# A change to a kernel

A Trainium2 kernel in raw Bass. Each change is traced through the code before it is run; then its result is given, and at the end why.

## The inputs

The reference program's inputs, by name, type and shape:

~~~text
L0_attn_hidden: float32 [4, 1024, 128]
L0_attn_Wk: float32 [32, 128]
L0_attn_Wv: float32 [32, 128]
L0_attn_Wq: float32 [32, 128]
L0_attn_Wo: float32 [128, 32]
L0_attn_ckw: float32 [32, 4]
L0_attn_ckb: float32 [32]
L0_attn_cvw: float32 [32, 4]
L0_attn_cvb: float32 [32]
L0_attn_cqw: float32 [32, 4]
L0_attn_cqb: float32 [32]
L0_attn_mW1: float32 [32, 32]
L0_attn_mW2: float32 [32, 32]
L0_attn_aW: float32 [32, 128]
L0_attn_ab: float32 [32]
L0_attn_eW: float32 [32, 128]
L0_attn_eb: float32 [32]
L0_attn_tW: float32 [32, 128]
L0_attn_tb: float32 [32]
L0_attn_norm_g: float32 [128]
L0_attn_gW: float32 [128, 128]
L0_attn_gb: float32 [128]
L0_ffn_Wqkv: float32 [6, 128, 3072]
L0_ffn_q_scale: float32 [6, 64]
L0_ffn_k_scale: float32 [6, 64]
L0_ffn_Wo: float32 [6, 1024, 128]
L0_ffn_ln_g: float32 [6, 128]
L0_ffn_ln_b: float32 [6, 128]
L0_ffn_W1: float32 [6, 128, 682]
L0_ffn_b1: float32 [6, 682]
L0_ffn_W2: float32 [6, 341, 128]
L0_ffn_b2: float32 [6, 128]
~~~

## The kernel

This version passes the check below. Parts that the changes do not touch are left out, as marked.

~~~python
from contextlib import ExitStack
import numpy as np
import concourse.bass as bass
from concourse import mybir
ALU = mybir.AluOpType
ACT = mybir.ActivationFunctionType
AX = mybir.AxisListType
F32 = mybir.dt.float32
BF16 = mybir.dt.bfloat16
P = 128
LN_EXP = "natural_log_exp_and_others"
SIGMOID = "sigmoid_and_others"
GELU = "gelu_and_others"
def transformer(nc, x_mid, Wqkv, q_scale, k_scale, Wo, ln_g, ln_b, W1, b1, W2, b2,
                rotary, masks, ident_in, center_in, out, DEPTH=6):
    DIM = Wqkv.shape[1]
    INNER = Wo.shape[1]
    DH = q_scale.shape[1]
    HEADS = INNER // DH
    PAIRS = HEADS // 2
    HALF = DH // 2
    B = 4
    WIN = P // B
    NW = x_mid.shape[1] // DIM
    S = NW * WIN
    HC = W2.shape[2] // DIM
    LAYERS = DEPTH
    TILES = LAYERS * NW
# ... lines 29 to 31 left out
    with ExitStack() as ctx:
        def sb(name, shape, dt=F32):
            return ctx.enter_context(nc.sbuf_tensor(name, shape, dt))
        def sem(name):
            return nc.alloc_semaphore(name)
        XS = sb("XS", [P, B, S + 1])
# ... lines 38 to 40 left out
        wo = sb("wo", [P, 2, PAIRS * DIM])
# ... lines 42 to 46 left out
        ident = sb("ident", [P, P])
# ... lines 48 to 50 left out
        maskb = sb("maskb", [P, 3 * PAIRS * 2 * WIN], BF16)
        R0 = ctx.enter_context(nc.psum_tensor("R0", [P, 1024], F32))
        R2 = ctx.enter_context(nc.psum_tensor("R2", [P, 1024], F32))
        R4 = ctx.enter_context(nc.psum_tensor("R4", [P, 1024], F32))
# ... lines 55 to 66 left out
def prep(nc, e):
    (XS, MS, w1, b1c, b2c, qks, ident, ones, identb, maskb, R0, R2, b6) = (e[k] for k in (
        "XS", "MS", "w1", "b1c", "b2c", "qks", "ident", "ones", "identb", "maskb", "R0", "R2", "b6"))
    DIM, DH, HALF, NW, HC, LAYERS, PAIRS, WIN, B = (e[k] for k in ("DIM", "DH", "HALF", "NW", "HC", "LAYERS", "PAIRS", "WIN", "B"))
# ... lines 71 to 73 left out
    with ExitStack() as ctx:
        def sb(name, shape, dt=F32):
            return ctx.enter_context(nc.sbuf_tensor(name, shape, dt))
# ... lines 77 to 89 left out
        banks = [R0[:, 0:512], R0[:, 512:1024], R2[:, 0:512], R2[:, 512:1024]]
        @block.tensor
        def _(pe):
            pe.wait_ge(s_in, 16 * 7)
            for g in range(GROUPS):
# ... lines 95 to 97 left out
                for j in range(G):
                    w = G * g + j
                    mm = pe.transpose(banks[g % 4][:, j * P:(j + 1) * P], X[:, w * DIM:(w + 1) * DIM], ident[:, :])
# ... lines 101 to 110 left out
        def _(act):
            for g in range(GROUPS):
                act.wait_ge(t_mm, g + 1)
                dst = XS[64:128, :, g * G * WIN + 1:(g + 1) * G * WIN + 1].rearrange("p b (w i) -> p w b i", w=G)
                act.activation(dst, spread(banks[g % 4], slice(64, 128), g), ACT.Copy).then_inc(t_up, 1)
# ... lines 116 to 123 left out
        def _(dve):
            dve.memset(XS[64:128, :, 0:1], 0.0)
            dve.memset(MS[64:128, :, 0:1], 0.0)
            for g in range(GROUPS):
                dve.wait_ge(t_mm, g + 1)
                dst = XS[0:64, :, g * G * WIN:(g + 1) * G * WIN].rearrange("p b (w i) -> p w b i", w=G)
                dve.tensor_copy(dst, spread(banks[g % 4], slice(0, 64), g)).then_inc(t_lo, 1)
            dve.wait_ge(s_in, 16 * 7)
            dve.tensor_copy(identb[:, :], ident[:, :])
            dve.tensor_copy(maskb[:, :].rearrange("p (m c k) -> p m c k", m=3, c=PAIRS),
                            maskf[:, :, :].unsqueeze(2).to_broadcast([P, 3, PAIRS, 2 * WIN]))
# ... lines 135 to 139 left out
def loads(nc, e, d):
    tab, wqkv, wo, w1, w2, b2c, qks, ident, center = (e[k] for k in (
        "tab", "wqkv", "wo", "w1", "w2", "b2c", "qks", "ident", "center"))
    DIM, DH, HALF, LAYERS = (e[k] for k in ("DIM", "DH", "HALF", "LAYERS"))
    X, lng, lnb, b1r, maskf, x_in, s_in, w1_in, m_in = (d[k] for k in (
        "X", "lng", "lnb", "b1r", "maskf", "x_in", "s_in", "w1_in", "m_in"))
    with ExitStack() as ctx:
        block = ctx.enter_context(nc.Block())
        @block.sync
        def _(sp):
            sp.dma_start(X[:, :], e["x_mid"]).then_inc(x_in, 16)
            sp.dma_start(ident[:, :], e["ident_in"]).then_inc(s_in, 16)
# ... lines 152 to 172 left out
def layer_norm(nc, e, X, resid, tag):
    DIM, NW = e["DIM"], e["NW"]
# ... lines 175 to 177 left out
    with ExitStack() as ctx:
        def sb(name, shape, dt=F32):
            return ctx.enter_context(nc.sbuf_tensor(name, shape, dt))
# ... lines 181 to 263 left out
        if resid is None and e["x_ready"] is not None:
            @block.gpsimd
            def _(pool):
                pool.wait_ge(done, GROUPS)
                pool.sem_inc(e["x_ready"], NW)
def finish(nc, e):
    XS, ident, R0, R2 = (e[k] for k in ("XS", "ident", "R0", "R2"))
    DIM, NW, WIN = (e[k] for k in ("DIM", "NW", "WIN"))
    G = 4
    GROUPS = NW // G
    with ExitStack() as ctx:
        X = ctx.enter_context(nc.sbuf_tensor("X", [P, NW * DIM], F32))
        x_tile = ctx.enter_context(nc.sbuf_tensor("x_tile", [P, 2, P], F32))
        gathered = nc.alloc_semaphore("f_gathered")
        t_mm = nc.alloc_semaphore("f_mm")
        t_ev = nc.alloc_semaphore("f_ev")
        banks = [R0[:, 0:512], R0[:, 512:1024], R2[:, 0:512], R2[:, 512:1024]]
        with nc.Block() as block:
            @block.vector
            def _(dve):
                for w in range(NW):
                    if w >= 2:
                        dve.wait_ge(t_mm, w - 1)
                    xv = x_tile[:, w % 2, :].rearrange("p (b i) -> p b i", i=WIN)
                    dve.tensor_copy(xv[0:64], lower(XS, w)).then_inc(gathered, 1)
                    dve.tensor_copy(xv[64:128], upper(XS, w)).then_inc(gathered, 1)
            @block.tensor
            def _(pe):
                for w in range(NW):
                    g, j = w // G, w % G
                    if j == 0 and g >= 4:
                        pe.wait_ge(t_ev, g - 3)
                    pe.wait_ge(gathered, 2 * w + 2)
                    pe.transpose(banks[g % 4][:, j * P:(j + 1) * P], x_tile[:, w % 2, :], ident[:, :]).then_inc(t_mm, 1)
            @block.scalar
            def _(act):
                for g in range(GROUPS):
                    act.wait_ge(t_mm, G * (g + 1))
                    act.activation(X[:, g * G * DIM:(g + 1) * G * DIM], banks[g % 4][:, :], ACT.Copy).then_inc(t_ev, 1)
        layer_norm(nc, dict(DIM=DIM, NW=NW, out=e["out"], x_ready=None), X, e["x_mid"], "last")
def stream(nc, e):
    (XS, MS, tab, wqkv, wo, w1, w2, b1c, b2c, qks, ident, center, ones, identb, maskb, R0, R2, R4, b6, b7) = (e[k] for k in (
        "XS", "MS", "tab", "wqkv", "wo", "w1", "w2", "b1c", "b2c", "qks", "ident", "center", "ones", "identb", "maskb",
        "R0", "R2", "R4", "b6", "b7"))
    DIM, DH, HALF, NW, HC, LAYERS, PAIRS, WIN, HEADS, INNER, TILES, B = (e[k] for k in (
        "DIM", "DH", "HALF", "NW", "HC", "LAYERS", "PAIRS", "WIN", "HEADS", "INNER", "TILES", "B"))
    QKS, SHIFT = e["QKS"], e["LOG2_SHIFT"]
    wqkv_in, wo_in = e["wqkv_in"], e["wo_in"]
    K2 = 2 * WIN
    HS = PAIRS * K2
    PEEL = 6
    with ExitStack() as ctx:
        def sb(name, shape, dt=F32):
            return ctx.enter_context(nc.sbuf_tensor(name, shape, dt))
        x_tile = sb("xt", [P, 2, P])
        q_squares = sb("q_squares", [P, INNER])
        k_squares = sb("k_squares", [P, INNER])
        q_sums = sb("q_sums", [P, HEADS, 2])
        k_sums = sb("k_sums", [P, HEADS, 2])
        q_clamped = sb("q_clamped", [P, HEADS])
        k_clamped = sb("k_clamped", [P, HEADS])
        q_log = sb("q_log", [P, HEADS])
        k_log = sb("k_log", [P, HEADS])
        q_rnorm = sb("q_rnorm", [P, HEADS])
        k_rnorm = sb("k_rnorm", [P, HEADS])
        normed_q = sb("normed_q", [P, INNER])
        normed_k = sb("normed_k", [P, INNER])
        rotated_q = sb("rotated_q", [P, INNER])
        rotated_k = sb("rotated_k", [P, INNER])
        scaled_tables = sb("scaled_tables", [P, 4 * DH])
        queries_t = sb("queries_t", [P, PAIRS, P])
        keys_t = sb("keys_t", [P, 2, PAIRS, P])
        row_max = sb("row_max", [P, 2, PAIRS])
        probs = sb("probs", [P, PAIRS, 2, K2])
        prob_sum = sb("prob_sum", [P, HEADS])
        inv_prob_sum = sb("inv_prob_sum", [P, HEADS])
        probs_t = sb("probs_t", [P, PAIRS, P])
        values_raw = sb("values_raw", [P, 2, 2, PAIRS * DH])
        values_ring = sb("values_ring", [P, B, PAIRS * DH])
        attn_out = sb("attn_out", [P, INNER])
        attn_out_t = sb("attn_out_t", [P, PAIRS, P])
        centred_squares = sb("centred_squares", [P, P])
        log_var = sb("log_var", [P, P])
        rstd = sb("rstd", [P, P])
        normed_mid = sb("normed_mid", [P, P])
        gate_gelu = sb("gate_gelu", [P, HC, P])
        activated = sb("activated", [P, HC, P])
        eps = sb("eps", [P, 1])
        norm_shift = sb("norm_shift", [P, 1])
        names = ("buffers_cleared keys_cleared weights_ready x_copied x_ready queries_made keys_made values_made "
                 "q_squared k_squared q_summed k_summed q_sums_clamped k_sums_clamped q_logged k_logged "
                 "q_rnorm_ready k_rnorm_ready q_normed k_normed tables_scaled q_sin k_sin q_cos k_cos "
                 "q_rotated k_rotated q_transposed k_transposed q_in_sbuf k_in_sbuf scores_made row_maxima "
                 "maxima_subtracted exps_made exp_sums sums_inverted probs_transposed probs_in_sbuf "
                 "values_in_sbuf values_by_key attn_issued attn_made attn_normed attn_transposed attn_in_sbuf attn_projected "
                 "mid_added mid_centred mid_squared variance_made variance_logged rstd_ready mid_normed "
                 "gate_made gelu_made hidden_made activations_made ffn_projected").split()
        s = {n: nc.alloc_semaphore("s_" + n) for n in names}
        block = ctx.enter_context(nc.Block())
        Q4 = lambda t: t.rearrange("p (h s d) -> p h s d", s=2, d=HALF)
        swapped = lambda t: Q4(t)[:, :, ::-1, :]
        heads = lambda t: t.rearrange("p (h d) -> p h d", d=DH)
        flat = lambda t: t.rearrange("p c k -> p (c k)")
        tokens = lambda t: t.rearrange("p (b i) -> p b i", i=WIN)
        def table(i):
            return scaled_tables[:, i * DH:(i + 1) * DH].rearrange("p (s d) -> p s d", s=2).unsqueeze(1).to_broadcast([P, HEADS, 2, HALF])
        def drive(eng, body):
            for l in range(LAYERS):
                for n in range(l * NW, l * NW + PEEL):
                    body(n, n % 2)
                with eng.Fori(l * NW + PEEL, (l + 1) * NW - 1, 2) as n:
                    body(n, 0, l)
                    body(n + 1, 1, l)
            for n in range(TILES, TILES + PEEL):
                body(n, n % 2)
        def layer(t, l):
            return t // NW if l is None else l
        def window(t, l):
            return t % NW if l is None else t - l * NW
        def here(t, l):
            return l is not None or 0 <= t < TILES
        def wait(eng, name, t, l):
            if l is not None or t >= 0:
                eng.wait_ge(s[name], t + 1)
        @block.tensor
        def _(pe):
            def project(n, par, l, part, region, sig):
                for h in range(2):
                    o = part * INNER + 512 * h
                    mm = pe.matmul(region[:, 512 * h:512 * h + 512], x_tile[:, par, :], wqkv[:, layer(n, l) % 2, o:o + 512],
# ... lines 394 to 401 stand in the diff
                    if l is None and n % NW == 0:
                        pe.wait_ge(s["weights_ready"], n // NW + 1)
                    wait(pe, "x_copied", n, l)
                    wait(pe, "attn_normed", n - 3, l)
                    if not here(n - 3, l):
                        wait(pe, "q_normed", n - 1, l)
                    project(n, par, l, 0, R4, "queries_made")
                if here(n - 3, l):
                    wait(pe, "attn_normed", n - 3, l)
                    if here(n - 1, l):
                        wait(pe, "values_in_sbuf", n - 1, l)
                    else:
                        wait(pe, "attn_in_sbuf", n - 4, l)
                    transposes(R2, attn_out, "attn_transposed")
                if here(n - 5, l):
                    wait(pe, "activations_made", n - 5, l)
                    for c in range(HC):
                        mm = pe.matmul(b7[:, 384:512], w2[:, layer(n - 5, l), c * DIM:(c + 1) * DIM], activated[:, c, :],
                                       start=(c == 0), stop=(c == HC - 1))
                    mm.then_inc(s["ffn_projected"], 1)
                if here(n - 1, l):
                    wait(pe, "q_rotated", n - 1, l)
                    wait(pe, "variance_logged", n - 4, l)
                    if not here(n - 4, l):
                        wait(pe, "maxima_subtracted", n - 2, l)
                    transposes(R0, rotated_q, "q_transposed")
                if here(n, l):
                    wait(pe, "attn_in_sbuf", n - 3, l)
                    if not here(n - 3, l):
                        wait(pe, "values_in_sbuf", n - 1, l)
                    project(n, par, l, 1, R2, "keys_made")
                if here(n - 3, l):
                    wait(pe, "attn_in_sbuf", n - 3, l)
                    wait(pe, "mid_normed", n - 4, l)
                    for p in range(PAIRS):
                        mm = pe.matmul(b6[:, 0:P], wo[:, layer(n - 3, l) % 2, p * DIM:(p + 1) * DIM], attn_out_t[:, p, :],
                                       start=(p == 0), stop=(p == PAIRS - 1))
                    mm.then_inc(s["attn_projected"], 1)
                if here(n - 1, l):
                    wait(pe, "k_rotated", n - 1, l)
                    wait(pe, "q_in_sbuf", n - 1, l)
                    transposes(R0, rotated_k, "k_transposed")
                if here(n - 4, l):
                    wait(pe, "mid_normed", n - 4, l)
                    wait(pe, "x_ready", n - 5, l)
                    for c in range(HC):
                        mm = pe.matmul(b7[:, c * P:(c + 1) * P], w1[:, layer(n - 4, l), (HC + c) * P:(HC + c + 1) * P], normed_mid[:, :],
                                       start=True, stop=True)
                    mm.then_inc(s["gate_made"], 1)
                if here(n - 2, l):
                    wait(pe, "exps_made", n - 2, l)
                    if here(n, l):
                        wait(pe, "q_normed", n, l)
                    else:
                        wait(pe, "attn_normed", n - 3, l)
                    transposes(R4, probs[:, :, :, :].rearrange("p c a k -> p (c a k)"), "probs_transposed")
                if here(n - 1, l):
                    wait(pe, "k_in_sbuf", n - 1, l)
                    if l is None and (n - 1) % NW == 0:
                        pe.wait_ge(s["keys_cleared"], (n - 1) // NW + 1)
                    m = 2 - par if l is not None or (n - 1) % NW else 0
                    for a in range(2):
                        pe.matmul(R0[:, a * HS:(a + 1) * HS], identb[:, :], maskb[:, m * HS:(m + 1) * HS],
                                  start=True, stop=False, skip_group_check=True)
                    for p in range(PAIRS):
                        for a in range(2):
                            q = slice(64 * a, 64 * a + 64)
                            for b in range(B):
                                t = slice(b * WIN, (b + 1) * WIN)
                                mm = pe.matmul(R0[t, a * HS + p * K2:a * HS + (p + 1) * K2], queries_t[q, p, t], keys_t[q, :, p, t],
                                               start=False, stop=True, skip_group_check=True)
                    mm.then_inc(s["scores_made"], 1)
                if here(n - 2, l):
                    wait(pe, "probs_in_sbuf", n - 2, l)
                    pe.wait_ge(s["values_by_key"], (n - 1) * (16 * 2 * B))
                    pe.sem_inc(s["attn_issued"], 1)
                    for p in range(PAIRS):
                        for a in range(2):
                            q = slice(64 * a, 64 * a + 64)
                            o = a * (INNER // 2) + p * DH
                            for b in range(B):
                                t = slice(b * WIN, (b + 1) * WIN)
                                mm = pe.matmul(R4[t, o:o + DH], probs_t[q, p, t], values_ring[q, b, p * DH:(p + 1) * DH],
                                               start=True, stop=True)
                    mm.then_inc(s["attn_made"], 1)
                if here(n - 3, l):
                    wait(pe, "mid_added", n - 3, l)
                    pe.matmul(b6[:, P:2 * P], center[:, :], MS[:, :, bass.ds(window(n - 3, l) * WIN, WIN)],
                              start=True, stop=True).then_inc(s["mid_centred"], 1)
                if here(n, l):
                    wait(pe, "k_normed", n, l)
                    project(n, par, l, 2, R2, "values_made")
                if here(n - 4, l):
                    wait(pe, "gelu_made", n - 4, l)
                    for c in range(HC):
                        mm = pe.matmul(b7[:, c * P:(c + 1) * P], w1[:, layer(n - 4, l), c * P:(c + 1) * P], normed_mid[:, :],
                                       start=True, stop=True)
                    mm.then_inc(s["hidden_made"], 1)
                if here(n - 3, l):
                    wait(pe, "mid_squared", n - 3, l)
                    if here(n - 1, l):
                        wait(pe, "maxima_subtracted", n - 1, l)
                    else:
                        wait(pe, "variance_logged", n - 4, l)
                    pe.matmul(R0[:, 0:P], ones[:, :], centred_squares[:, :], start=True, stop=True).then_inc(s["variance_made"], 1)
            pe.wait_ge(s["buffers_cleared"], 6)
            drive(pe, body)
        @block.scalar
        def _(act):
            def rnorm(t, l, clamped, clamp_sig, log, log_sig, dst, free_sig, sig):
                wait(act, clamp_sig, t, l)
                act.activation(log[:, :], clamped[:, :], ACT.Ln, scale=float(2 ** SHIFT)).then_inc(s[log_sig], 1)
                wait(act, log_sig, t, l)
                wait(act, free_sig, t - 1, l)
                act.activation(dst[:, :], log[:, :], ACT.Exp, bias=norm_shift[:, 0:1], scale=-0.5).then_inc(s[sig], 1)
            def body(n, par, l=None):
                if here(n, l):
                    wait(act, "queries_made", n, l)
                    wait(act, "q_summed", n - 1, l)
                    act.activation(q_squares[:, :], R4[:, :], ACT.Square).then_inc(s["q_squared"], 1)
                if here(n - 1, l):
                    wait(act, "q_transposed", n - 1, l)
                    wait(act, "scores_made", n - 2, l)
                    act.activation(flat(queries_t[:, :, :]), R0[:, :], ACT.Copy).then_inc(s["q_in_sbuf"], 1)
                if here(n, l):
                    rnorm(n, l, q_clamped, "q_sums_clamped", q_log, "q_logged", q_rnorm, "q_normed", "q_rnorm_ready")
                    wait(act, "keys_made", n, l)
                    wait(act, "k_summed", n - 1, l)
                    act.activation(k_squares[:, :], R2[:, :], ACT.Square).then_inc(s["k_squared"], 1)
                if here(n - 1, l):
                    wait(act, "k_transposed", n - 1, l)
                    wait(act, "scores_made", n - 2, l)
                    act.activation(flat(keys_t[:, 1 - par, :, :]), R0[:, :], ACT.Copy).then_inc(s["k_in_sbuf"], 1)
                if here(n, l):
                    rnorm(n, l, k_clamped, "k_sums_clamped", k_log, "k_logged", k_rnorm, "k_normed", "k_rnorm_ready")
                if here(n - 2, l):
                    wait(act, "probs_transposed", n - 2, l)
                    wait(act, "attn_made", n - 3, l)
                    act.activation(flat(probs_t[:, :, :]), R4[:, :], ACT.Copy).then_inc(s["probs_in_sbuf"], 1)
                if here(n - 4, l):
                    act.preload_act_table_set(GELU)
                    wait(act, "gate_made", n - 4, l)
                    wait(act, "activations_made", n - 5, l)
                    for c in range(HC):
                        ins = act.activation(gate_gelu[:, c, :], b7[:, c * P:(c + 1) * P], ACT.Gelu,
                                             bias=b1c[:, layer(n - 4, l), HC + c:HC + c + 1])
                    ins.then_inc(s["gelu_made"], 1)
                    act.preload_act_table_set(LN_EXP)
                if here(n - 3, l):
                    wait(act, "mid_centred", n - 3, l)
                    wait(act, "variance_made", n - 4, l)
                    act.activation(centred_squares[:, :], b6[:, P:2 * P], ACT.Square).then_inc(s["mid_squared"], 1)
                if here(n - 1, l):
                    wait(act, "maxima_subtracted", n - 1, l)
                    pr = probs[:, :, :, :].rearrange("p c a k -> p (c a k)")
                    act.activation(pr, pr, ACT.Exp, scale=QKS).then_inc(s["exps_made"], 1)
                if here(n, l):
                    wait(act, "values_made", n, l)
                    if l is not None or n > 1:
                        act.wait_ge(s["values_by_key"], (n - 1) * (16 * 2 * B))
                    act.activation(values_raw[:, par, :, :].rearrange("p a (c d) -> p c a d", d=DH),
                                   R2[:, :].rearrange("p (c a d) -> p c a d", a=2, d=DH), ACT.Copy).then_inc(s["values_in_sbuf"], 1)
                if here(n - 3, l):
                    wait(act, "variance_made", n - 3, l)
                    act.activation(log_var[:, :], R0[:, 0:P], ACT.Ln, bias=eps[:, 0:1], scale=1.0 / DIM).then_inc(s["variance_logged"], 1)
                    wait(act, "variance_logged", n - 3, l)
                    wait(act, "mid_normed", n - 4, l)
                    act.activation(rstd[:, :], log_var[:, :], ACT.Exp, scale=-0.5).then_inc(s["rstd_ready"], 1)
                if here(n - 2, l):
                    wait(act, "attn_transposed", n - 2, l)
                    wait(act, "attn_projected", n - 3, l)
                    act.activation(flat(attn_out_t[:, :, :]), R2[:, :], ACT.Copy).then_inc(s["attn_in_sbuf"], 1)
            act.preload_act_table_set(LN_EXP)
            act.wait_ge(s["buffers_cleared"], 6)
            drive(act, body)
        @block.vector
        def _(dve):
            dve.memset(keys_t[:, :, :, :], 0.0).then_inc(s["buffers_cleared"], 1)
            dve.memset(values_ring[:, :, :], 0.0).then_inc(s["buffers_cleared"], 1)
            dve.memset(q_sums[:, :, 1:2], 1e-24).then_inc(s["buffers_cleared"], 1)
            dve.memset(k_sums[:, :, 1:2], 1e-24).then_inc(s["buffers_cleared"], 1)
            dve.memset(eps[:, :], 1e-5).then_inc(s["buffers_cleared"], 1)
            dve.memset(norm_shift[:, :], 0.5 * SHIFT * float(np.log(2.0))).then_inc(s["buffers_cleared"], 1)
            dve.wait_ge(s["buffers_cleared"], 6)
            dve.sem_inc(s["keys_cleared"], 1)
            def square_sums(t, l, squares, sq_sig, sums, sum_sig, clamped, log_sig, sig):
                wait(dve, sq_sig, t, l)
                dve.tensor_reduce(sums[:, :, 0], heads(squares[:, :]), AX.X, ALU.add).then_inc(s[sum_sig], 1)
                wait(dve, sum_sig, t, l)
                wait(dve, log_sig, t - 1, l)
                dve.tensor_reduce(clamped[:, :], sums[:, :, :], AX.X, ALU.max).then_inc(s[sig], 1)
            def normed(t, l, region, rnorm, rn_sig, dst, free_sig, sig):
                wait(dve, rn_sig, t, l)
                wait(dve, free_sig, t - 1, l)
                dve.tensor_tensor(heads(dst[:, :]), heads(region[:, :]), rnorm[:, :].unsqueeze(2).to_broadcast([P, HEADS, DH]),
                                  ALU.mult).then_inc(s[sig], 1)
            def body(n, par, l=None):
                if here(n, l):
                    square_sums(n, l, q_squares, "q_squared", q_sums, "q_summed", q_clamped, "q_logged", "q_sums_clamped")
                    normed(n, l, R4, q_rnorm, "q_rnorm_ready", normed_q, "q_rotated", "q_normed")
                    square_sums(n, l, k_squares, "k_squared", k_sums, "k_summed", k_clamped, "k_logged", "k_sums_clamped")
                if here(n - 3, l):
                    w = window(n - 3, l)
                    wait(dve, "attn_projected", n - 3, l)
                    dve.tensor_tensor(lower(MS, w), tokens(b6[0:64, 0:P]), lower(XS, w), ALU.add)
                    dve.tensor_tensor(upper(MS, w), tokens(b6[64:128, 0:P]), upper(XS, w), ALU.add).then_inc(s["mid_added"], 1)
                if here(n, l):
                    normed(n, l, R2, k_rnorm, "k_rnorm_ready", normed_k, "k_rotated", "k_normed")
                if here(n - 1, l):
                    sv = R0[:, :].rearrange("p (a c k) -> p a c k", a=2, k=K2)
                    wait(dve, "scores_made", n - 1, l)
                    dve.tensor_reduce(row_max[:, :, :], sv, AX.X, ALU.max).then_inc(s["row_maxima"], 1)
                    if l is None and n % NW == 0 and n < TILES:
                        dve.memset(keys_t[:, 1, :, :], 0.0).then_inc(s["keys_cleared"], 1)
                    wait(dve, "row_maxima", n - 1, l)
                    wait(dve, "probs_transposed", n - 2, l)
                    dve.tensor_tensor(probs[:, :, :, :].rearrange("p c a k -> p a c k"), sv,
                                      row_max[:, :, :].unsqueeze(3).to_broadcast([P, 2, PAIRS, K2]), ALU.subtract).then_inc(s["maxima_subtracted"], 1)
                if here(n - 2, l):
                    wait(dve, "attn_made", n - 2, l)
                    wait(dve, "sums_inverted", n - 2, l)
                    wait(dve, "attn_transposed", n - 3, l)
                    dve.tensor_tensor(attn_out[:, :].rearrange("p (c a d) -> p c a d", a=2, d=DH),
                                      R4[:, :].rearrange("p (a c d) -> p c a d", a=2, d=DH),
                                      inv_prob_sum[:, :].rearrange("p (c a) -> p c a", a=2).unsqueeze(3).to_broadcast([P, PAIRS, 2, DH]),
                                      ALU.mult).then_inc(s["attn_normed"], 1)
                if here(n - 1, l):
                    wait(dve, "exps_made", n - 1, l)
                    dve.tensor_reduce(prob_sum[:, :], probs[:, :, :, :].rearrange("p c a k -> p (c a) k"), AX.X, ALU.add).then_inc(s["exp_sums"], 1)
                if here(n - 4, l):
                    wait(dve, "hidden_made", n - 4, l)
                    wait(dve, "gelu_made", n - 4, l)
                    wait(dve, "ffn_projected", n - 5, l)
                    for c in range(HC):
                        ins = dve.scalar_tensor_tensor(out=activated[:, c, :], in0=b7[:, c * P:(c + 1) * P],
                                                       scalar=b1c[:, layer(n - 4, l), c:c + 1], in1=gate_gelu[:, c, :],
                                                       op0=ALU.add, op1=ALU.mult)
                    ins.then_inc(s["activations_made"], 1)
                if here(n - 3, l):
                    wait(dve, "rstd_ready", n - 3, l)
                    wait(dve, "hidden_made", n - 4, l)
                    dve.tensor_tensor(normed_mid[:, :], b6[:, P:2 * P], rstd[:, :], ALU.mult).then_inc(s["mid_normed"], 1)
                if here(n - 4, l):
                    t = n - 4
                    w, b2 = window(t, l), b2c[:, layer(t, l):layer(t, l) + 1]
                    wait(dve, "ffn_projected", t, l)
                    if here(t + 1, l):
                        wait(dve, "x_copied", t + 1, l)
                    dve.scalar_tensor_tensor(out=lower(XS, w), in0=tokens(b7[0:64, 384:512]), scalar=b2[0:64], in1=lower(MS, w),
                                             op0=ALU.add, op1=ALU.add)
                    dve.scalar_tensor_tensor(out=upper(XS, w), in0=tokens(b7[64:128, 384:512]), scalar=b2[64:128], in1=upper(MS, w),
                                             op0=ALU.add, op1=ALU.add).then_inc(s["x_ready"], 1)
                if here(n - 1, l):
                    wait(dve, "exp_sums", n - 1, l)
                    dve.reciprocal(inv_prob_sum[:, :], prob_sum[:, :]).then_inc(s["sums_inverted"], 1)
# ... lines 657 to 690 left out
        def _(sp):
            def values(t, par, l=None):
                sp.wait_ge(s["values_in_sbuf"], t + 1)
                if l is not None or t > 0:
                    sp.wait_ge(s["attn_made"], t)
                for a in range(2):
                    for b in range(B):
                        q = 64 * a + WIN * par
                        sp.dma_start(values_ring[q:q + WIN, b, :], values_raw[b * WIN:(b + 1) * WIN, par, a, :]).then_inc(s["values_by_key"], 16)
# ... lines 700 to 702 left out
            sp.sem_inc(s["weights_ready"], 1)
            for l in range(LAYERS):
# ... lines 705 to 707 left out
                if l + 1 < LAYERS:
# ... lines 709 to 712 left out
                    if l >= 1:
                        sp.wait_ge(s["attn_projected"], t0)
# ... lines 715 to 719 left out
                if l + 1 < LAYERS:
                    sp.wait_ge(wqkv_in, 16 * (l + 2))
                    sp.wait_ge(wo_in, 16 * (l + 2))
                    sp.sem_inc(s["weights_ready"], 1)
                values(t0 + NW - 2, 0)
                values(t0 + NW - 1, 1)
            sp.wait_ge(s["values_by_key"], TILES * 16 * 2 * B)
def memory(nc, hidden, proj, cols, mW1T, mW2T, mW2, WoT, gWT, norm_g, gb, mean_in, ident_in, x_mid):
    B, WIN = 4, P // 4
    DIM = gWT.shape[0]
    D = mW1T.shape[0]
    NW = hidden.shape[1] // DIM
# ... lines 732 to 734 left out
    with ExitStack() as ctx:
        def sb(name, shape, dt=F32):
            return ctx.enter_context(nc.sbuf_tensor(name, shape, dt))
        Y = sb("Y", [P, NW * DIM])
        hT = sb("hT", [P, NW, P])
        big = sb("big", [P, 9, S])
        ident = sb("m_ident", [P, P])
        MT = sb("MT", [C, B, S])
        E = sb("E", [C, B, S])
        banks = [ctx.enter_context(nc.psum_tensor(f"bank{i}", [P, 512], F32)) for i in range(8)]
# ... lines 745 to 752 left out
def load_and_norm(nc, e):
    with ExitStack() as ctx:
# ... lines 755 to 757 left out
        def _(sp):
            sp.dma_start(e["Y"][:, :], e["hidden"]).then_inc(x_in, 16)
            sp.dma_start(e["ident"][:, :], e["ident_in"]).then_inc(x_in, 16)
# ... lines 761 to 763 left out
def gates(nc, e):
    Y, hT, big, ident, MT, E, banks = (e[k] for k in ("Y", "hT", "big", "ident", "MT", "E", "banks"))
    B, WIN, DIM, D, NW, S, C, NC = (e[k] for k in ("B", "WIN", "DIM", "D", "NW", "S", "C", "NC"))
    H2 = S // 512
    with ExitStack() as ctx:
        def sb(name, shape, dt=F32):
            return ctx.enter_context(nc.sbuf_tensor(name, shape, dt))
# ... lines 771 to 799 left out
        def _(pool):
# ... lines 801 to 806 left out
            pool.tensor_copy(MT[:, :, :].rearrange("p b (c t) -> p (b c) t", t=C),
                             ident[0:C, 0:C].unsqueeze(1).to_broadcast([C, B * NC, C])).then_inc(s["pad"], 1)
# ... lines 809 to 811 left out
        def _(pe):
            for g in range(NW // 4):
                if g >= 2:
                    pe.wait_ge(s["t_ev"], g - 1)
                for j in range(4):
                    w = 4 * g + j
                    mm = pe.transpose(banks[g % 2][:, j * P:(j + 1) * P], Y[:, w * DIM:(w + 1) * DIM], ident[:, :])
# ... lines 819 to 822 left out
            for i in ORDER:
                for h in range(H2):
                    if n >= 3:
                        pe.wait_ge(s["p_ev"], n - 2)
                    for b in range(B):
                        mm = pe.matmul(banks[2 + n % 3][b * D:(b + 1) * D, :], pw[:, i, :],
# ... lines 829 to 833 left out
            for i in range(3):
                pe.wait_ge(s["p_ev"], 2 * H2) if i < 2 else pe.wait_ge(s["sp"], H2)
                for h in range(H2):
                    if n >= 3:
                        pe.wait_ge(s["m_ev"], n - 2)
                    pe.matmul(banks[5 + n % 3][:, :], mean[:, :], sg[:, i, 512 * h:512 * h + 512],
                              start=True, stop=True).then_inc(s["m_mm"], 1)
                    n += 1
            for i in range(2):
                for b in range(B):
                    for h in range(H2):
                        pe.wait_ge(s["m_ev"], n - 2)
                        pe.matmul(banks[5 + n % 3][0:C, :], sel[:, b, :], sg[:, i, 512 * h:512 * h + 512],
# ... lines 847 to 849 left out
        def _(act):
# ... lines 851 to 853 left out
            for i in ORDER:
                if i == 5:
                    act.preload_act_table_set(LN_EXP)
                for h in range(H2):
                    src = banks[2 + n % 3][:, :]
                    hs = slice(512 * h, 512 * h + 512)
                    act.wait_ge(s["p_mm"], n + 1)
                    if i in (3, 4):
                        act.activation(sg[:, i - 3, hs], src, ACT.Sigmoid, bias=cl[:, 12 + i:13 + i]).then_inc(s["p_ev"], 1)
                    elif i == 5:
                        act.activation(sg[:, 2, hs], src, ACT.Identity, bias=cl[:, 17:18]).then_inc(s["p_ev"], 1)
# ... lines 865 to 874 left out
                    else:
                        act.activation(cin[:, i, PAD + 512 * h:PAD + 512 * h + 512], src, ACT.Copy).then_inc(s["p_ev"], 1)
# ... lines 877 to 879 left out
            for i in range(3):
                for h in range(H2):
                    act.wait_ge(s["m_mm"], n + 1)
                    act.activation(gm[:, i, 512 * h:512 * h + 512], banks[5 + n % 3][:, :], ACT.Identity,
                                   bias=offset[:, i:i + 1], scale=factor[i]).then_inc(s["m_ev"], 1)
                    n += 1
            for i, dst in ((0, aM), (1, eM)):
                for b in range(B):
                    for h in range(H2):
                        act.wait_ge(s["m_mm"], n + 1)
                        act.activation(dst[:, b, 512 * h:512 * h + 512], banks[5 + n % 3][0:C, :], ACT.Identity,
# ... lines 891 to 893 left out
        def _(dve):
# ... lines 895 to 899 left out
            for g in range(NW // 4):
                dve.wait_ge(s["t_mm"], g + 1)
                dve.tensor_copy(hT[:, 4 * g:4 * (g + 1), :].rearrange("p w n -> p (w n)"), banks[g % 2][:, :]).then_inc(s["t_ev"], 1)
            for h in range(H2):
                hs = slice(512 * h, 512 * h + 512)
# ... lines 905 to 936 left out
def chunks(nc, ctx0, e):
    big, ident, MT, E, banks = (e[k] for k in ("big", "ident", "MT", "E", "banks"))
    B, WIN, DIM, D, NW, S, C, NC = (e[k] for k in ("B", "WIN", "DIM", "D", "NW", "S", "C", "NC"))
    RT = ctx0.enter_context(nc.sbuf_tensor("RT", [D, NW, P], F32))
    BD = B * D
    with ExitStack() as ctx:
        def sb(name, shape, dt=F32):
            return ctx.enter_context(nc.sbuf_tensor(name, shape, dt))
# ... lines 945 to 958 left out
        error = sb("error", [C, BD])
# ... lines 960 to 990 left out
        pN, pZ, pR, pT, pQ0, pQ1, pU0, pU1 = banks
# ... lines 992 to 1063 left out
        def _(pe):
# ... lines 1065 to 1067 left out
            def nat_t(n, loop):
# ... lines 1069 to 1071 left out
                pe.sem_inc(s["small_products_issued"], 1)
                for i in range(5):
                    out = pN[0:C, i * P:(i + 1) * P] if i < 4 else pZ[0:C, 384:512]
                    mm = pe.transpose(out, staged[:, i, :], ident[:, :])
                mm.then_inc(s["tokens_transposed"], 1)
            def body(c, par, loop=False):
# ... lines 1078 to 1100 left out
                if here(c, loop):
# ... lines 1102 to 1104 left out
                    for b in range(B):
                        mm = pe.transpose(pT[0:D, b * C:(b + 1) * C], hidden[:, par, b * D:(b + 1) * D], ident[0:C, 0:C])
# ... lines 1107 to 1114 left out
                if here(c, loop):
# ... lines 1116 to 1118 left out
                    for b in range(B):
                        mm = pe.transpose(pT[0:D, B * C + b * C:B * C + (b + 1) * C], error[:, b * D:(b + 1) * D], ident[0:C, 0:C])
# ... lines 1121 to 1133 left out
                if here(R, loop):
# ... lines 1135 to 1138 left out
                    pe.sem_inc(s["small_products_issued"], 1)
                    for i in range(3):
                        for b in range(B):
                            bank = (pQ0, pQ1)[i // 2]
                            o = (i % 2) * B * C + b * C
                            mm = pe.transpose(bank[0:D, o:o + C], hidden_q[:, i, b * D:(b + 1) * D], ident[0:C, 0:C])
# ... lines 1145 to 1154 left out
                if here(c, loop):
# ... lines 1156 to 1159 left out
                    for b in range(B):
                        d = slice(b * D, (b + 1) * D)
# ... lines 1162 to 1181 left out
        def _(act):
            for m, src in ((0, e["mW1T"]), (1, e["mW2T"]), (2, e["mW2"])):
                for b in range(B):
                    act.dma_start(state[:, 0, m, b, 0, :], src).then_inc(s["state_loaded"], 16)
            act.preload_act_table_set(LN_EXP)
            def body(c, par, loop=False):
# ... lines 1188 to 1196 left out
                if here(c, loop):
                    wait(act, "hidden_transposed", c)
                    wait(act, "hidden_by_queries", c - 2, loop)
                    act.activation(hidden_t[:, par, :, :].rearrange("p b t -> p (b t)"), pT[0:D, 0:B * C], ACT.Copy).then_inc(s["hidden_t_in_sbuf"], 1)
                    wait(act, "error_transposed", c)
                    wait(act, "dhidden_made", c - 1, loop)
                    act.activation(error_t[:, :, :].rearrange("p b t -> p (b t)"), pT[0:D, B * C:2 * B * C], ACT.Copy).then_inc(s["error_t_in_sbuf"], 1)
# ... lines 1204 to 1209 left out
                if here(R, loop):
# ... lines 1211 to 1213 left out
                    act.activation(hf[:, 0:512], pQ0[0:D, :], ACT.Copy).then_inc(s["query_hidden_t_in_sbuf"], 1)
                    act.activation(hf[:, 512:768], pQ1[0:D, 0:256], ACT.Copy).then_inc(s["query_hidden_t_in_sbuf"], 1)
                if here(n, loop):
# ... lines 1217 to 1221 left out
                    act.activation(by_token[:, 1 - par, 0:4, :].rearrange("p i d -> p (i d)"), pN[0:C, :], ACT.Copy)
                    act.activation(by_token[:, 1 - par, 4, :], pZ[0:C, 384:512], ACT.Copy).then_inc(s["tokens_in_sbuf"], 1)
                if here(R, loop):
                    wait(act, "read_made", R)
                    act.activation(RT[:, bass.ds(R * (C // WIN), C // WIN), :].rearrange("p w (b i) -> p w b i", b=B),
                                   pQ1[0:D, B * C:2 * B * C].rearrange("p (b w i) -> p w b i", b=B, i=WIN), ACT.Copy).then_inc(s["read_in_sbuf"], 1)
# ... lines 1228 to 1356 left out
def output(nc, e):
    Y, hT, banks, RT = e["Y"], e["hT"], e["banks"], e["RT"]
    B, WIN, DIM, D, NW, S = (e[k] for k in ("B", "WIN", "DIM", "D", "NW", "S"))
# ... lines 1360 to 1362 left out
    with ExitStack() as ctx:
        def sb(name, shape, dt=F32):
            return ctx.enter_context(nc.sbuf_tensor(name, shape, dt))
# ... lines 1366 to 1375 left out
        on = sb("on", [P, 2, N])
# ... lines 1377 to 1389 left out
        def _(pe):
            pe.wait_ge(s["w_in"], 64)
            for g in range(GROUPS):
                if g >= 2:
                    pe.wait_ge(s["on"], g - 1)
                for j in range(G):
                    w = G * g + j
                    mm = pe.matmul(banks[g % 2][:, j * DIM:(j + 1) * DIM], RT[:, w, :], woT[:, :], start=True, stop=True)
# ... lines 1398 to 1400 left out
                for j in range(G):
                    w = G * g + j
                    mm = pe.matmul(banks[2 + g % 2][:, j * DIM:(j + 1) * DIM], hT[:, w, :], gwT[:, :], start=True, stop=True)
                mm.then_inc(s["g_mm"], 1)
        @block.scalar
        def _(act):
            act.preload_act_table_set(LN_EXP)
            act.wait_ge(s["ep"], 1)
            for g in range(GROUPS):
# ... lines 1410 to 1412 left out
                act.activation(osq[:, g % 2, :], banks[g % 2][:, :], ACT.Square).then_inc(s["sq"], 1)
# ... lines 1414 to 1418 left out
        def _(dve):
            dve.memset(ep[:, :], 1e-6).then_inc(s["ep"], 1)
            dve.wait_ge(s["w_in"], 64)
            for g in range(GROUPS):
# ... lines 1423 to 1428 left out
                dve.tensor_tensor(w3(ga[:, r, :]), w3(banks[2 + r][:, :]), bc(gbb), ALU.add).then_inc(s["ga"], 1)
# ... lines 1430 to 1432 left out
                dve.tensor_tensor(w3(on[:, r, :]), w3(banks[r][:, :]), rm[:, g, :].unsqueeze(2).to_broadcast([P, G, DIM]),
# ... lines 1434 to 1509 left out
~~~

## The check

Each version is built for the chip and then run in the instruction-level simulator with its race detector on. The run must end, and the outputs must be finite and agree with the reference within bounds. A version can fail by a data race, a semaphore race, a deadlock, NaN or inf, wrong values, a read of memory that it has not written, or a refusal by the build. The simulator fills memory that was never written with NaN and refuses most reads of bytes that still belong to an earlier tile.

## Change 1, to the kernel above

~~~diff
--- before.py
+++ after.py
@@ -394,8 +394,11 @@
                                    start=True, stop=True)
                 mm.then_inc(s[sig], 1)
             def transposes(region, src, sig):
-                for p in range(PAIRS):
-                    mm = pe.transpose(region[:, p * P:(p + 1) * P], src[:, p * P:(p + 1) * P], ident[:, :])
+                for i in range(2 * PAIRS):
+                    r = i % 2
+                    p = (i // 4) + (PAIRS // 2) * ((i // 2 + r) % 2)
+                    t = slice(64 * r, 64 * (r + 1))
+                    mm = pe.transpose(region[:, p * P + 64 * r:p * P + 64 * (r + 1)], src[t, p * P:(p + 1) * P], ident[t, t])
                 mm.then_inc(s[sig], 1)
             def body(n, par, l=None):
                 if here(n, l):
~~~

### Trace

1. The single hunk rewrites `transposes(region, src, sig)` on the PE queue. Previously 8 full transposes covered [128,128] blocks; now there are `2 * PAIRS` of them, each taking source rows `t` (64 partitions), identity `ident[t, t]`, and writing 64 columns of a block. It touches R0 (`q_transposed`, `k_transposed`), R2 (`attn_transposed`) and R4 (`probs_transposed`), with sources rotated_q, rotated_k, attn_out and probs. The increment stays on the last transpose.

2. Sizes. Region is 1024 fp32 columns, two 2 KiB banks. `flat(queries_t)` of PAIRS*P columns is copied from all of `R0[:, :]`, so PAIRS*128 = 1024 and PAIRS = 8. `PAIRS // 2` is 4. Blocks p = 0..3 lie in the first bank and 4..7 in the second.

3. Does every half-block get written once? By hand:
   i=0: r=0, p=0. i=1: r=1, p=4. i=2: r=0, p=4. i=3: r=1, p=0.
   i=4: r=0, p=1. i=5: r=1, p=5. i=6: r=0, p=5. i=7: r=1, p=1.
   i=8..11 use p=2 and 6 the same way. i=12: r=0, p=3. i=13: r=1, p=7. i=14: r=0, p=7. i=15: r=1, p=3.
   All 16 (p, r) pairs occur once, so no column is left stale.

4. Are the values and shapes right? The source slice is [64,128] and the identity slice is [64,64], both starting at partition 64r. `in.T @ identity` gives [128,64] with out[q,j] = src[64r+j, pP+q], placed at column pP+64r+j. That is the former layout. `ident[t, t]` is a diagonal block of the loaded identity, hence an identity. Starts 0 and 64 are legal row positions. The probs argument is a 2-D [128,1024] view, so `src[t, ...]` slices it validly.

5. Could clearing of has_written bits damage a neighbour half? A transpose clears bits for the bank but not data, and nothing in `transposes` accumulates. The later scores group starts with the mask matmul at `start=True`, which covers each bank's 512 columns. The data survives.

6. Is one increment on the last transpose enough? The Trainium skill's tensor engine page says matmuls start and end in program order, even on different row groups. i=15 ends last, so the `q_in_sbuf` copy waiting on `q_transposed` sees all 16. The semaphore counts stay one per call.

7. What of two row tiles running together? K=64 at partition 0 uses array rows 0-63; K=64 at partition 64 uses rows 64-127. Such matmuls are concurrent. The skill's PSUM page says different row tiles may not access one PSUM bank at the same time, that software must synchronise them, and that collisions were measured for the same bank × quadrant. Each output here spans 128 partitions, all four quadrants.

8. Test the adjacent pairs. i=0 (r0, first bank) with i=1 (r1, second bank): disjoint. i=1 (r1, second bank) with i=2 (r0, second bank): same bank, same quadrants, different row tiles. i=3 (r1, first bank) with i=4 (r0, first bank): the same. i=13 with i=14 both hit the second bank. No wait stands inside the loop.

9. Might row-group reuse keep i=1 and i=2 apart? i=2 needs row group 0, which i=0 holds. But i=1 starts only some 4 ns after i=0 and ends after it, so when row group 0 frees, i=1 is still writing the second bank as i=2 begins. Program order gives start and end order, not separation. The alternation protects (0,1) and (2,3), but not (1,2) or (3,4).

10. Compare the existing row-tiled code: scores write `R0[t, a * HS + ...]` with HS = 512, and attention uses `o = a * (INNER // 2) + p * DH`. There row tile a always owns bank a, so concurrent row tiles never meet. The new loop breaks that separation in every call, the first being the q transposes of R0 at n=1.

11. Neighbours: the waits ahead of each `transposes` call are unchanged and still guard the region against ACT and DVE readers. No slot, wait or buffer changed, so neither a deadlock nor an unwritten read appears.

12. Weighing: data mapping, coverage and signalling hold. The fault found is unsynchronised PE writes from row tiles 0 and 1 into one bank and quadrant, at i=1/i=2 first. The forecast is a PSUM bank conflict reported as a data race; the remaining doubt is whether the overlap of a few nanoseconds is counted.

Verdict before the run: it fails with a data race (chance of passing: 27 in 100).

### Result

The version failed with a data race.

~~~text
PsumBankConflict: PSUM bank conflict (core 0): PE WRITE(R0) and the earlier PE WRITE(R0) both use PSUM bank 1, partitions 0-31, and nothing orders them: the earlier instruction is PE instruction #1604 and engine PE is only synchronized with PE instructions through #1598. PSUM collision: two Tensor Engine matmuls from different row tiles (stationary operands at SBUF partitions 64 and 0, tiling mode 64x128) write the same PSUM bank quadrant (partitions 0-127 and 0-127) without ordering. The PE array runs different row tiles of one tiling mode concurrently; on trn2 this is NRT error 1004 (PSUM_COLLISION) at 4 or more fp32 columns per matmul and silently wrong sums at 1-2 columns.
Prior Instruction I-3340 :  PE Matmult out=[dt.float32@R0_set+576:[[1024, 128], [1, 64]]] in=[dt.float32@ident_set+8256:[[128, 64], [1, 64]], dt.float32@rotated_q_set+66048:[[1024, 64], [1, 128]]] start_tensor_calc=True stop_tensor_calc=True is_transpose=True tile_size=(64, 128) tile_position=(64, 0) 
Current Instruction I-3341 :  PE Matmult out=[dt.float32@R0_set+512:[[1024, 128], [1, 64]]] in=[dt.float32@ident_set:[[128, 64], [1, 64]], dt.float32@rotated_q_set+512:[[1024, 64], [1, 128]]] start_tensor_calc=True stop_tensor_calc=True is_transpose=True tile_size=(64, 128) tile_position=(0, 0) 
~~~

## Trying a fix

Step 8 found it: I-3340 at R0+576 is i=1, from partition 64, and I-3341 at R0+512 is i=2, from partition 0, both in bank 1. Giving row tile r bank r removes every cross-tile write; the four ScalarE copies must then restore the column order.

~~~diff
--- before.py
+++ after.py
@@ -365,4 +365,6 @@
         heads = lambda t: t.rearrange("p (h d) -> p h d", d=DH)
         flat = lambda t: t.rearrange("p c k -> p (c k)")
+        halves = lambda t: t.rearrange("p c (r j) -> p c r j", r=2)
+        banked = lambda t: t.rearrange("p (r c j) -> p c r j", r=2, j=64)
         tokens = lambda t: t.rearrange("p (b i) -> p b i", i=WIN)
         def table(i):
@@ -397,7 +399,8 @@
                 for i in range(2 * PAIRS):
                     r = i % 2
-                    p = (i // 4) + (PAIRS // 2) * ((i // 2 + r) % 2)
+                    p = i // 2
                     t = slice(64 * r, 64 * (r + 1))
-                    mm = pe.transpose(region[:, p * P + 64 * r:p * P + 64 * (r + 1)], src[t, p * P:(p + 1) * P], ident[t, t])
+                    o = 512 * r + 64 * p
+                    mm = pe.transpose(region[:, o:o + 64], src[t, p * P:(p + 1) * P], ident[t, t])
                 mm.then_inc(s[sig], 1)
             def body(n, par, l=None):
@@ -526,5 +529,5 @@
                     wait(act, "q_transposed", n - 1, l)
                     wait(act, "scores_made", n - 2, l)
-                    act.activation(flat(queries_t[:, :, :]), R0[:, :], ACT.Copy).then_inc(s["q_in_sbuf"], 1)
+                    act.activation(halves(queries_t[:, :, :]), banked(R0[:, :]), ACT.Copy).then_inc(s["q_in_sbuf"], 1)
                 if here(n, l):
                     rnorm(n, l, q_clamped, "q_sums_clamped", q_log, "q_logged", q_rnorm, "q_normed", "q_rnorm_ready")
@@ -535,5 +538,5 @@
                     wait(act, "k_transposed", n - 1, l)
                     wait(act, "scores_made", n - 2, l)
-                    act.activation(flat(keys_t[:, 1 - par, :, :]), R0[:, :], ACT.Copy).then_inc(s["k_in_sbuf"], 1)
+                    act.activation(halves(keys_t[:, 1 - par, :, :]), banked(R0[:, :]), ACT.Copy).then_inc(s["k_in_sbuf"], 1)
                 if here(n, l):
                     rnorm(n, l, k_clamped, "k_sums_clamped", k_log, "k_logged", k_rnorm, "k_normed", "k_rnorm_ready")
@@ -541,5 +544,5 @@
                     wait(act, "probs_transposed", n - 2, l)
                     wait(act, "attn_made", n - 3, l)
-                    act.activation(flat(probs_t[:, :, :]), R4[:, :], ACT.Copy).then_inc(s["probs_in_sbuf"], 1)
+                    act.activation(halves(probs_t[:, :, :]), banked(R4[:, :]), ACT.Copy).then_inc(s["probs_in_sbuf"], 1)
                 if here(n - 4, l):
                     act.preload_act_table_set(GELU)
@@ -574,5 +577,5 @@
                     wait(act, "attn_transposed", n - 2, l)
                     wait(act, "attn_projected", n - 3, l)
-                    act.activation(flat(attn_out_t[:, :, :]), R2[:, :], ACT.Copy).then_inc(s["attn_in_sbuf"], 1)
+                    act.activation(halves(attn_out_t[:, :, :]), banked(R2[:, :]), ACT.Copy).then_inc(s["attn_in_sbuf"], 1)
             act.preload_act_table_set(LN_EXP)
             act.wait_ge(s["buffers_cleared"], 6)
~~~

Row tile 0 now writes columns 0 to 511 and row tile 1 columns 512 to 1023 of each region, so neighbouring transposes never share a bank. Each copy puts column 512r+64p+j back at block p, column 64r+j, so later readers see the old layout. Waits and increments are unchanged. The new risk is the four-dimensional access pattern in the copies, but the values_raw copy already uses one of that rank. A pass is likely. Chance of passing: 91 in 100.

The patched version passed the check.

The run confirms that the patched layout, copies included, passes the check; the patched version was not run on a chip. The patch cures the fault: both row tiles stay and no wait is added. It gives up the old PSUM block order, so each of the four copies now reads with strides where it read one contiguous row. No other printed loop needs mending. The forecast's access-pattern risk did not materialise.

## Why change 1 failed

The rule that decides the case is in the Trainium skill's PSUM page and again in the message: different row tiles of one tiling mode must not write one bank and quadrant at the same time, and software must order them. Before the change each transpose took all 128 source partitions, so there was one row tile and queue order was enough. The split into two row tiles took that protection away.

A chip can be harmed as well if the writes overlap: at 64 fp32 columns, above the measured threshold of 4, the page gives error 1004 for such writes (this kernel on a chip: not run).

The trace in hindsight. The forecast was right, and for the real cause. Step 8 decided it; step 3's sixteen (p, r) pairs hold, and so does step 10's contrast with the scores and attention loops, whose layout the patched version follows. Step 9's timing inside the array was an inference from the 4 ns spacing; the checker needs only missing order between the row tiles, so the result does not confirm that timing. The doubt in step 12, whether a few nanoseconds of overlap count, is settled for the checker: the missing order was enough. The failing run stopped before it reached the later pairs, such as i=3 with i=4.

To carry over. When full-height PE operations are split into row tiles, here at partitions 0 and 64, list the bank of each output in issue order and check every pair of writes from different row tiles that nothing orders, including the pair where the alternation turns over. Two such writes of one tiling mode need different banks or quadrants, or a wait or an explicit drain that orders them. Giving each row tile its own PSUM bank, as the patch does, needs no wait. If that moves columns, the copies that read the region must follow the new order.
